# A change to a kernel

A Trainium2 kernel in raw Bass. Each change is traced through the code before it is run; then its result is given, and at the end why.

## The inputs

The reference program's inputs, by name, type and shape:

~~~text
x: float32 [64, 128, 256]
adj: float32 [128, 128]
L0_gnn_w_qkv: float32 [256, 768]
L0_gnn_w_proj: float32 [256, 256]
L0_gnn_b_proj: float32 [256]
L0_gnn_ln_gamma: float32 [256]
L0_gnn_ln_beta: float32 [256]
L1_gnn_w3_w: float32 [256, 512]
L1_gnn_w3_b: float32 [256]
L1_gnn_u3_w: float32 [256, 256]
L1_gnn_u3_b: float32 [256]
L1_gnn_w4_w: float32 [256, 512]
L1_gnn_w4_b: float32 [256]
L1_gnn_w5_w: float32 [256, 512]
L1_gnn_w5_b: float32 [256]
L1_gnn_u5_w: float32 [256, 256]
L1_gnn_u5_b: float32 [256]
L2_gnn_W: float32 [256, 256]
L2_gnn_a: float32 [512, 1]
L2_gnn_beta: float32 [1]
L3_gnn_Wq: float32 [256, 256]
L3_gnn_Wk: float32 [256, 256]
L3_gnn_Wv: float32 [256, 256]
~~~

## The kernel

This version passes the check below. Parts that the changes do not touch are left out, as marked.

~~~python
from contextlib import ExitStack
import concourse.bass as bass
from concourse import mybir
F32 = mybir.dt.float32
F32R = mybir.dt.float32r
F16 = mybir.dt.float16
ALU = mybir.AluOpType
ACT = mybir.ActivationFunctionType
AX_X = mybir.AxisListType.X
P = 128
HEADS = 8
LN_EPS = 1e-5
ALPHA = 0.2
STEPS = 3
GR = 2
GROUPS = range(4)
# ... lines 17 to 34 left out
        at = SHIFTS[g] * whole / len(GROUPS)
# ... lines 36 to 41 left out
IN_BANK = rises_of(
    [("t_ps", 1), ("qkv_ps", 3)] + GR * [("tile_ps", 2), ("score_ps", 1), ("pT_ps", 2), ("pv_ps", 1)]
# ... lines 44 to 47 left out
BY_SCALAR = rises_of(
# ... lines 49 to 55 left out
BY_VECTOR = rises_of(
    [("t_lo", 1), ("qkv_lod", 3)] + GR * [("max_step", 2), ("pT_lod", 2), ("o_step", 2)]
    + [("t_lo", 1), ("proj_done", 1), ("moment", 3), ("nmr_done", 1), ("scaled_done", 1), ("resid_done", 1),
       ("moment", 3), ("nmr_done", 1), ("h16_split", 1), ("h16_lod", 1), ("t_lo", 1)]
    + [e for t in range(STEPS) for e in ([("a_lod", 1), ("rh_step", 3), ("h_step", 3)]
                                         + ([("hs_hid", 1), ("hs_lod", 1), ("h16_lod", 1)] if t < STEPS - 1 else
                                            [("resid_done", 1), ("moment", 3)]))]
    + [("nmr_done", 1), ("t_lo", 1), ("s1_done", 1), ("gl_done", 1), ("edge_step", 4), ("einv_done", 1),
       ("eT_lod", 1), ("gp_done", 1), ("clip_done", 1), ("elu_done", 1), ("resid_done", 1), ("moment", 3),
       ("nmr_done", 1)]
    + [("t_lo", 1), ("tq_lod", 1), ("rel_done", 1), ("vv_lod", 1), ("rel_hid", 1), ("rel_lod", 1), ("ss_done", 1),
       ("resid_done", 1), ("moment", 3), ("nmr_done", 1)])
BY_POOL = rises_of([("xo_done", 1), ("xob_done", 1), ("rstd_done", 4), ("rn_done", 1), ("rstd_done", 1)])
class Rises:
# ... lines 70 to 75 stand in the diff
    def __init__(self, rises, name):
        self.rises = rises
# ... lines 78 to 87 stand in the diff
    HD = D // HEADS
    SCALE = float(HD) ** -0.5
    KC = D // P
    TRIPS = B // (GR * len(GROUPS))
    COLS = GR * N
    HW = HD + 1
    assert N == P and COLS == 256 and KC == 2 and B % (GR * len(GROUPS)) == 0
    with ExitStack() as ctx:
        def sb(name, shape, dt):
            return ctx.enter_context(nc.sbuf_tensor(name, shape, dt))
        def sem(name):
            return ctx.enter_context(nc.semaphore(name))
        def per_group(name, shape, dt):
            return [sb(f"{name}_{g}", shape, dt) for g in GROUPS]
# ... lines 102 to 109 left out
            return t.rearrange("p a b -> p (a b)")
        ident = sb("ident", [P, P], F32)
        ident16 = sb("ident16", [P, P], F16)
        ones = sb("ones", [P, 2], F32)
        gate_cell = sb("gate_cell", [P, 1], F32)
        neg_half = sb("neg_half", [P, GR], F32)
        adj_sb = sb("adj_sb", [P, N], F32)
        adjT16 = sb("adjT16", [P, N], F16)
        far_id = sb("far_id", [P, P], F16)
        far16 = sb("far16", [P, 4, N], F16)
        qkv_hi = sb("qkv_hi", [P, KC, 3 * D], F32R)
        qkv_lo = sb("qkv_lo", [P, KC, 3 * D], F32R)
        proj_hi = sb("proj_hi", [P, KC, D], F32R)
        proj_lo = sb("proj_lo", [P, KC, D], F32R)
        wt_hi = sb("wt_hi", [P, 6, KC, D], F32R)
        wt_lo = sb("wt_lo", [P, 6, KC, D], F32R)
        gat_hi = sb("gat_hi", [P, KC, D + 2], F32R)
        gat_lo = sb("gat_lo", [P, KC, D + 2], F32R)
        wa2_hi = sb("wa2_hi", [P, KC, P], F32R)
        wa2_lo = sb("wa2_lo", [P, KC, P], F32R)
# ... lines 130 to 210 left out
        in_bank = Rises(ctx, nc, "in_bank", IN_BANK)
        by_scalar = Rises(ctx, nc, "by_scalar", BY_SCALAR)
        by_vector = Rises(ctx, nc, "by_vector", BY_VECTOR)
        by_pool = Rises(ctx, nc, "by_pool", BY_POOL)
        x_loads = Rises(ctx, nc, "x_loads", ["x_loaded"] * 16)
        stores = Rises(ctx, nc, "stores", ["out_stored"] * 16)
        x_loaded = x_loads.kind("x_loaded")
        out_stored = stores.kind("out_stored")
        t_ps, t_hi, t_lo = in_bank.kind("t_ps"), by_scalar.kind("t_hi"), by_vector.kind("t_lo")
        qkv_ps, qkv_hid, qkv_lod = in_bank.kind("qkv_ps"), by_scalar.kind("qkv_hid"), by_vector.kind("qkv_lod")
        tile_ps = in_bank.kind("tile_ps")
        score_ps = in_bank.kind("score_ps")
        max_step = by_vector.kind("max_step")
        prob_done = by_scalar.kind("prob_done")
        pT_ps, pT_hid, pT_lod = in_bank.kind("pT_ps"), by_scalar.kind("pT_hid"), by_vector.kind("pT_lod")
        pv_ps = in_bank.kind("pv_ps")
        o_step = by_vector.kind("o_step")
        proj_ps, proj_done = in_bank.kind("proj_ps"), by_vector.kind("proj_done")
        xo_done = by_pool.kind("xo_done")
        xob_done = by_pool.kind("xob_done")
        scaled_done = by_vector.kind("scaled_done")
        resid_done = by_vector.kind("resid_done")
        moment = by_vector.kind("moment")
        rstd_done = by_pool.kind("rstd_done")
        nmr_done = by_vector.kind("nmr_done")
        norm_done = by_scalar.kind("norm_done")
        hT_done = by_scalar.kind("hT_done")
        h16_split = by_vector.kind("h16_split")
        h16_hid, h16_lod = by_scalar.kind("h16_hid"), by_vector.kind("h16_lod")
        a_ps, a_hid, a_lod = in_bank.kind("a_ps"), by_scalar.kind("a_hid"), by_vector.kind("a_lod")
        r_ps, r_done = in_bank.kind("r_ps"), by_scalar.kind("r_done")
        z_ps, z_done = in_bank.kind("z_ps"), by_scalar.kind("z_done")
        rh_step = by_vector.kind("rh_step")
        hv_ps, hv_done = in_bank.kind("hv_ps"), by_scalar.kind("hv_done")
        h_step = by_vector.kind("h_step")
        hs_hid, hs_lod = by_vector.kind("hs_hid"), by_vector.kind("hs_lod")
        hn_ps = in_bank.kind("hn_ps")
        gat_ps, s1_done, gb_done, gl_done = (in_bank.kind("gat_ps"), by_vector.kind("s1_done"),
                                             by_scalar.kind("gb_done"), by_vector.kind("gl_done"))
        s2_ps, s12_done = in_bank.kind("s2_ps"), by_scalar.kind("s12_done")
        edge_step = by_vector.kind("edge_step")
        eexp_done, einv_done = by_scalar.kind("eexp_done"), by_vector.kind("einv_done")
        eT_ps, eT_hid, eT_lod = in_bank.kind("eT_ps"), by_scalar.kind("eT_hid"), by_vector.kind("eT_lod")
        gp_ps, gp_done = in_bank.kind("gp_ps"), by_vector.kind("gp_done")
        clip_done, elu_exp, elu_done = (by_vector.kind("clip_done"), by_scalar.kind("elu_exp"),
                                        by_vector.kind("elu_done"))
        tq_ps, tq_hid, tq_lod = in_bank.kind("tq_ps"), by_scalar.kind("tq_hid"), by_vector.kind("tq_lod")
        rv_ps = in_bank.kind("rv_ps")
        vv_hid, vv_lod = by_scalar.kind("vv_hid"), by_vector.kind("vv_lod")
        rel_done, sq_done = by_vector.kind("rel_done"), by_scalar.kind("sq_done")
        rel_hid, rel_lod = by_vector.kind("rel_hid"), by_vector.kind("rel_lod")
        ss_ps, ss_done, rn_done = in_bank.kind("ss_ps"), by_vector.kind("ss_done"), by_pool.kind("rn_done")
        ov_ps = in_bank.kind("ov_ps")
        INNER, AFTER0, AFTER1, AFTER2, AFTER3 = range(5)
# ... lines 265 to 269 left out
        def issue(steps, trips, order, before=True, after=True):
# ... lines 271 to 304 left out
        ] + [
            (bias_raw[:, n, c:c + 1], v[c * P:(c + 1) * P].rearrange("(p a) -> p a", a=1))
            for n, v in enumerate((w3_b, w4_b, w5_b, u3_b, u5_b)) for c in range(KC)
# ... lines 308 to 310 left out
        def _(sp):
            def load(g, trip):
                sp.dma_start(x_in[g][:, :, :], x_rows[:, bass.ds(trip * (len(GROUPS) * GR) + g * GR, GR), :]) \
                    .then_inc(x_loaded[g], 16)
# ... lines 315 to 324 stand in the diff
                load(g, 0)
            for dst, src in loads:
# ... lines 327 to 333 stand in the diff
            pool.wait_ge(ident_made, 1)
# ... lines 335 to 337 left out
            nc.gpsimd.memset(ones[:, :], 1.0).then_inc(ident_made, 1)
            for g in GROUPS:
# ... lines 340 to 360 stand in the diff
                           "norm1": rsqrt_of(AFTER1), "norm2": rsqrt_of(AFTER2), "squares": squares,
                           "norm3": rsqrt_of(AFTER3)})
        @block.tensor
        def _(pe):
# ... lines 365 to 373 left out
            def transposed(g, b, src):
# ... lines 375 to 378 left out
                last.then_inc(t_ps[g], 1)
# ... lines 380 to 390 left out
            def rows_times(g, i, dst, w_hi, w_lo, start=True):
# ... lines 392 to 408 stand in the diff
                last.then_inc(qkv_ps[g], 1)
# ... lines 410 to 425 stand in the diff
                            last = nc.tensor.matmul(bank(g, j % 2)[:, q * N:(q + 1) * N], a[g][rows, c, at],
                                                    b[g][rows, c, at], start=False, stop=(n == 2),
                                                    skip_group_check=True)
                    if j < 2:
# ... lines 430 to 436 stand in the diff
                                                   prob[g][:, 4 * b + s, :], ident[:, :])
                    last.then_inc(pT_ps[g], 1)
# ... lines 439 to 474 stand in the diff
                            last = nc.tensor.matmul(chunked(bank(g, 1))[:, c, i * N:(i + 1) * N],
                                                    a[g][:, i, c * P:(c + 1) * P], adjT16[:, :],
# ... lines 477 to 514 stand in the diff
            def mixed_rows(g, b, done):
                for i in range(GR):
                    for n, (a, m) in enumerate(((eT_hi, g_hi), (eT_hi, g_lo), (eT_lo, g_hi))):
                        last = nc.tensor.matmul(bank(g, b)[:, i * D:(i + 1) * D], a[g][:, i, :],
# ... lines 519 to 547 stand in the diff
            srcs = [summed[0], summed[1], summed[2], square_raw[0], summed[3], square_raw[2]]
# ... lines 549 to 568 left out
        def _(act):
            def whole(t):
# ... lines 571 to 601 stand in the diff
                                                bias=neg_max[g][:, s:s + 1], scale=SCALE)
# ... lines 603 to 675 stand in the diff
                          "scores": scores, "weights": weights, "o_transpose": high_part(1, 1),
                          "inner_norm": normalised(INNER, temp), "norm0": normalised(AFTER0, feat),
                          "state_transpose": state_transpose, "neighbours": neighbours, "reset_gate": reset_gate,
                          "update_gate": update_gate, "new_value": new_value, "state_rows": state_rows,
                          "norm1": normalised(AFTER1, feat), "f2_transpose": high_part(3, 1), "features": features,
                          "edges": edges, "edge_exp": edge_exp, "edge_transpose": edge_transpose, "elu": elu,
                          "norm2": normalised(AFTER2, feat), "f3_transpose": high_part(4, 1), "fold": fold,
                          "relate": relate, "squares": squares, "norm3": normalised(AFTER3, out_sb)})
        @block.vector
        def _(dve):
# ... lines 686 to 691 left out
            dve.wait_ge(ident_made, 4 + 2 * len(GROUPS))
# ... lines 693 to 736 left out
            for g in GROUPS:
# ... lines 738 to 742 left out
            dve.wait_ge(prep_v, 44 + 2 * KC * len(GROUPS))
# ... lines 744 to 750 stand in the diff
            def moments(g, n, trip):
# ... lines 752 to 920 stand in the diff
                          "project": project, "inner_norm": shift(INNER), "rescale": rescale, "norm0": shift(AFTER0),
                          "state_transpose": state_transpose, "neighbours": neighbours, "reset_gate": reset_gate,
                          "new_value": new_value, "state_rows": state_rows, "norm1": shift(AFTER1),
                          "f2_transpose": low_part(3, 1), "features": features, "edges": edges,
                          "edge_transpose": edge_transpose, "edge_mix": edge_mix, "elu": elu, "norm2": shift(AFTER2),
                          "f3_transpose": low_part(4, 1), "fold": fold, "relate": relate, "squares": squares,
                          "relation_mix": relation_mix, "norm3": shift(AFTER3)})
# ... lines 928 to 950 left out
~~~

## The check

Each version is built for the chip and then run in the instruction-level simulator with its race detector on. The run must end, and the outputs must be finite and agree with the reference within bounds. A version can fail by a data race, a semaphore race, a deadlock, NaN or inf, wrong values, a read of memory that it has not written, or a refusal by the build. The simulator fills memory that was never written with NaN and refuses most reads of bytes that still belong to an earlier tile. The race detector takes semaphore waits and drains, with what follows from them, as order. Queue order serves between TensorE's matmuls and transposes, except in the row-tile case below; on another engine it does not order a compute instruction's write after an earlier compute instruction's read, whatever the distance. It also counts as data races, when nothing orders them, two engines on one PSUM bank and 32-partition quadrant, reads included; two matmuls from different row tiles of one tiling mode into one bank and quadrant; and two Pool instructions in which different Q7 cores both read or both write the same 16 partitions, the cores being counted from each operand's start partition. A wait on an engine's compute instruction covers its earlier compute instructions. Most reads of SBUF or PSUM bytes last written under another tensor's name are refused, padding included.

## Change 1, to the kernel above

~~~diff
--- before.py
+++ after.py
@@ -70,6 +70,8 @@
     def __init__(self, ctx, nc, name, order):
         self.sems = [ctx.enter_context(nc.semaphore(f"{name}_{g}")) for g in GROUPS]
         self.order = order
+    def head_start(self, g):
+        return 2 * g * len(self.order)
     def kind(self, name):
         return Kind(self, name)
 class Kind:
@@ -78,10 +80,10 @@
         self.places = [n + 1 for n, other in enumerate(rises.order) if other == name]
     def __getitem__(self, g):
         return self.rises.sems[g]
-    def at(self, trip, k):
+    def at(self, g, trip, k):
         per_trip = len(self.rises.order)
         place = self.places[k - 1] if k else self.places[-1] - per_trip
-        return trip * per_trip + place
+        return trip * per_trip + (place + self.rises.head_start(g))
 def gnn_stack_kernel(nc, x, adj, w_qkv, w_proj, b_proj, ln_gamma, ln_beta, w3_w, w3_b, u3_w, u3_b, w4_w, w4_b,
                      w5_w, w5_b, u5_w, u5_b, gat_w, gat_a, gat_beta, wq, wk, wv, out):
     B, N, D = x.shape
@@ -315,10 +317,10 @@
             def load_next(g, trip, _n):
                 if isinstance(trip, int) and trip == TRIPS - 1:
                     return
-                sp.wait_ge(xo_done[g], xo_done.at(trip, 1))
+                sp.wait_ge(xo_done[g], xo_done.at(g, trip, 1))
                 load(g, trip + 1)
             def norm3(g, trip, _n):
-                sp.wait_ge(norm_done[g], norm_done.at(trip, AFTER3 + 1))
+                sp.wait_ge(norm_done[g], norm_done.at(g, trip, AFTER3 + 1))
                 sp.dma_start(out_rows[:, bass.ds(trip * (len(GROUPS) * GR) + g * GR, GR), :], out_sb[g]) \
                     .then_inc(out_stored[g], 16)
             for g in GROUPS:
@@ -327,7 +329,7 @@
                 sp.dma_start(dst, src).then_inc(ld_weights, 16)
             program(sp, {"load_next": load_next, "norm3": norm3})
             for g in GROUPS:
-                sp.wait_ge(out_stored[g], out_stored.at(TRIPS, 0))
+                sp.wait_ge(out_stored[g], out_stored.at(g, TRIPS, 0))
         @block.gpsimd
         def _(pool):
             nc.gpsimd.memset(ident[:, :], 0.0).then_inc(ident_made, 1)
@@ -340,21 +342,21 @@
                 nc.gpsimd.memset(v_hi[g][:, :, :, HD:HW], 1.0).then_inc(ident_made, 1)
                 nc.gpsimd.memset(v_lo[g][:, :, :, HD:HW], 0.0).then_inc(ident_made, 1)
             def project(g, trip, _n):
-                pool.wait_ge(proj_done[g], proj_done.at(trip, 1))
+                pool.wait_ge(proj_done[g], proj_done.at(g, trip, 1))
                 nc.gpsimd.tensor_tensor(temp2[g], x_in[g][:, :, :], resid[g][:, :, :], ALU.add) \
                     .then_inc(xo_done[g], 1)
-                pool.wait_ge(xo_done[g], xo_done.at(trip, 1))
+                pool.wait_ge(xo_done[g], xo_done.at(g, trip, 1))
                 nc.gpsimd.tensor_tensor(temp2[g], temp2[g],
                                         lnbeta_row[:, :].unsqueeze(1).to_broadcast([P, GR, D]), ALU.add) \
                     .then_inc(xob_done[g], 1)
             def rsqrt_of(n):
                 def step(g, trip, _n):
-                    pool.wait_ge(moment[g], moment.at(trip, 3 * n + 3))
+                    pool.wait_ge(moment[g], moment.at(g, trip, 3 * n + 3))
                     nc.gpsimd.tensor_tensor(rstd[g][:, :], var_eps[g][:, :], neg_half[:, :], ALU.pow) \
                         .then_inc(rstd_done[g], 1)
                 return step
             def squares(g, trip, _n):
-                pool.wait_ge(ss_done[g], ss_done.at(trip, 1))
+                pool.wait_ge(ss_done[g], ss_done.at(g, trip, 1))
                 nc.gpsimd.tensor_tensor(rel_norm[g][:, :], sq_sum[g][:, :], neg_half[:, :], ALU.pow) \
                     .then_inc(rn_done[g], 1)
             program(pool, {"project": project, "inner_norm": rsqrt_of(INNER), "norm0": rsqrt_of(AFTER0),
@@ -392,17 +394,17 @@
                 return split_mm(dst, lambda k: fT_hi[g][:, k, i * P:(i + 1) * P],
                                 lambda k: fT_lo[g][:, k, i * P:(i + 1) * P], w_hi, w_lo, start, True, True)
             def x_transpose(g, trip, _n):
-                pe.wait_ge(x_loaded[g], x_loaded.at(trip, 16))
+                pe.wait_ge(x_loaded[g], x_loaded.at(g, trip, 16))
                 if not first(trip):
-                    pe.wait_ge(resid_done[g], resid_done.at(trip, 0))
+                    pe.wait_ge(resid_done[g], resid_done.at(g, trip, 0))
                 transposed(g, 0, x_in[g])
             def queries(g, trip, _n):
-                pe.wait_ge(t_lo[g], t_lo.at(trip, 1))
+                pe.wait_ge(t_lo[g], t_lo.at(g, trip, 1))
                 qkv_map(g, 1, 0).then_inc(qkv_ps[g], 1)
             def keys(g, trip, _n):
                 qkv_map(g, 0, D).then_inc(qkv_ps[g], 1)
             def values(g, trip, _n):
-                pe.wait_ge(qkv_lod[g], qkv_lod.at(trip, 1))
+                pe.wait_ge(qkv_lod[g], qkv_lod.at(g, trip, 1))
                 for i in range(GR):
                     last = rows_times(g, i, bank(g, 1)[:, i * D:(i + 1) * D], lambda k: qkv_hi[:, k, 2 * D:3 * D],
                                       lambda k: qkv_lo[:, k, 2 * D:3 * D], i == 0)
@@ -410,16 +412,16 @@
             def scores(g, trip, i):
                 at = slice(i * N, (i + 1) * N)
                 if i == 0:
-                    pe.wait_ge(qkv_lod[g], qkv_lod.at(trip, 3))
+                    pe.wait_ge(qkv_lod[g], qkv_lod.at(g, trip, 3))
                 else:
-                    pe.wait_ge(o_step[g], o_step.at(trip, 2 * i))
+                    pe.wait_ge(o_step[g], o_step.at(g, trip, 2 * i))
                 for b in range(2):
                     nc.tensor.matmul(bank(g, b), far_id[:, :], far16[:, :, :], start=True, stop=False,
                                      skip_group_check=True)
                 for j in range(4):
                     rows = slice(HD * j, HD * (j + 1))
                     if j >= 2:
-                        pe.wait_ge(tile_ps[g], tile_ps.at(trip, 2 * i + j - 1))
+                        pe.wait_ge(tile_ps[g], tile_ps.at(g, trip, 2 * i + j - 1))
                     for c in range(KC):
                         q = 2 * (j // 2) + c
                         for n, (a, b) in enumerate(((q_hi, k_hi), (q_hi, k_lo), (q_lo, k_hi))):
@@ -430,7 +432,7 @@
                         last.then_inc(tile_ps[g], 1)
                 last.then_inc(score_ps[g], 1)
             def weights(g, trip, i):
-                pe.wait_ge(prob_done[g], prob_done.at(trip, i + 1))
+                pe.wait_ge(prob_done[g], prob_done.at(g, trip, i + 1))
                 for b in range(2):
                     for s in range(4):
                         last = nc.tensor.transpose(bank(g, b)[:, s * N:(s + 1) * N],
@@ -439,36 +441,36 @@
             def mix(g, trip, i):
                 for s in range(HEADS):
                     if s % 4 == 0:
-                        pe.wait_ge(pT_lod[g], pT_lod.at(trip, 2 * i + s // 4 + 1))
+                        pe.wait_ge(pT_lod[g], pT_lod.at(g, trip, 2 * i + s // 4 + 1))
                     h = head_of(s)
                     dst = bank(g, 0)[:, h * HW:(h + 1) * HW]
                     for n, (a, b) in enumerate(((pT_hi, v_hi), (pT_hi, v_lo), (pT_lo, v_hi))):
                         last = nc.tensor.matmul(dst, a[g][:, s, :], b[g][:, i, h, :], start=(n == 0), stop=(n == 2))
                 last.then_inc(pv_ps[g], 1)
             def o_transpose(g, trip, _n):
-                pe.wait_ge(o_step[g], o_step.at(trip, 2 * GR))
+                pe.wait_ge(o_step[g], o_step.at(g, trip, 2 * GR))
                 transposed(g, 1, feat[g])
             def project(g, trip, _n):
-                pe.wait_ge(t_lo[g], t_lo.at(trip, 2))
+                pe.wait_ge(t_lo[g], t_lo.at(g, trip, 2))
                 for i in range(GR):
                     last = rows_times(g, i, bank(g, 0)[:, i * D:(i + 1) * D], lambda k: proj_hi[:, k, :],
                                       lambda k: proj_lo[:, k, :], i == 0)
                 last.then_inc(proj_ps[g], 1)
             def state_transpose(g, trip, _n):
-                pe.wait_ge(norm_done[g], norm_done.at(trip, AFTER0 + 1))
+                pe.wait_ge(norm_done[g], norm_done.at(g, trip, AFTER0 + 1))
                 transposed(g, 1, feat[g])
             def state_part(g, trip, t):
                 if t == 0:
-                    pe.wait_ge(t_lo[g], t_lo.at(trip, 3))
+                    pe.wait_ge(t_lo[g], t_lo.at(g, trip, 3))
                 else:
-                    pe.wait_ge(z_done[g], z_done.at(trip, t))
-                    pe.wait_ge(hs_lod[g], hs_lod.at(trip, t))
+                    pe.wait_ge(z_done[g], z_done.at(g, trip, t))
+                    pe.wait_ge(hs_lod[g], hs_lod.at(g, trip, t))
                 gate(g, 0, U3, fT_hi, fT_lo, True, False)
             def neighbours(g, trip, t):
                 if t == 0:
-                    pe.wait_ge(hT_done[g], hT_done.at(trip, 1))
+                    pe.wait_ge(hT_done[g], hT_done.at(g, trip, 1))
                 else:
-                    pe.wait_ge(h16_lod[g], h16_lod.at(trip, t + 1))
+                    pe.wait_ge(h16_lod[g], h16_lod.at(g, trip, t + 1))
                 for c in range(KC):
                     for i in range(GR):
                         for n, a in enumerate((h16_hi, h16_lo)):
@@ -477,38 +479,38 @@
                                                     start=(n == 0), stop=(n == 1))
                 last.then_inc(a_ps[g], 1)
             def reset_gate(g, trip, t):
-                pe.wait_ge(a_lod[g], a_lod.at(trip, t + 1))
+                pe.wait_ge(a_lod[g], a_lod.at(g, trip, t + 1))
                 gate(g, 0, W4, aT_hi, aT_lo, False, True).then_inc(r_ps[g], 1)
             def value_sums(g, trip, t):
                 gate(g, 1, W5, aT_hi, aT_lo, True, False)
             def update_gate(g, trip, t):
-                pe.wait_ge(r_done[g], r_done.at(trip, t + 1))
+                pe.wait_ge(r_done[g], r_done.at(g, trip, t + 1))
                 gate(g, 0, W34, aT_hi, aT_lo, False, True).then_inc(z_ps[g], 1)
             def new_value(g, trip, t):
-                pe.wait_ge(rh_step[g], rh_step.at(trip, 3 * t + 3))
+                pe.wait_ge(rh_step[g], rh_step.at(g, trip, 3 * t + 3))
                 gate(g, 1, U5, rh_hi, rh_lo, False, True).then_inc(hv_ps[g], 1)
             def state_rows(g, trip, t):
-                pe.wait_ge(h_step[g], h_step.at(trip, 3 * t + 3))
+                pe.wait_ge(h_step[g], h_step.at(g, trip, 3 * t + 3))
                 for i in range(GR):
                     for c in range(KC):
                         last = nc.tensor.transpose(bank(g, 1)[:, i * D + c * P:i * D + (c + 1) * P],
                                                    hT[g][:, c, i * N:(i + 1) * N], ident[:, :])
                 last.then_inc(hn_ps[g], 1)
             def f2_transpose(g, trip, _n):
-                pe.wait_ge(norm_done[g], norm_done.at(trip, AFTER1 + 1))
+                pe.wait_ge(norm_done[g], norm_done.at(g, trip, AFTER1 + 1))
                 transposed(g, 1, feat[g])
             def features(g, trip, _n):
-                pe.wait_ge(t_lo[g], t_lo.at(trip, 4))
+                pe.wait_ge(t_lo[g], t_lo.at(g, trip, 4))
                 for i in range(GR):
                     last = rows_times(g, i, bank(g, i)[:, 0:D + 2], lambda k: gat_hi[:, k, :],
                                       lambda k: gat_lo[:, k, :])
                 last.then_inc(gat_ps[g], 1)
             def edges(g, trip, _n):
-                pe.wait_ge(gl_done[g], gl_done.at(trip, 1))
+                pe.wait_ge(gl_done[g], gl_done.at(g, trip, 1))
                 split_mm(bank(g, 0)[:, 0:COLS], lambda k: wa2_hi[:, k, :], lambda k: wa2_lo[:, k, :],
                          lambda k: fT_hi[g][:, k, :], lambda k: fT_lo[g][:, k, :]).then_inc(s2_ps[g], 1)
             def edge_transpose(g, trip, _n):
-                pe.wait_ge(eexp_done[g], eexp_done.at(trip, 1))
+                pe.wait_ge(eexp_done[g], eexp_done.at(g, trip, 1))
                 for i in range(GR):
                     last = nc.tensor.transpose(bank(g, 1)[:, i * N:(i + 1) * N], edge2[g][:, i, :], ident[:, :])
                 last.then_inc(eT_ps[g], 1)
@@ -519,29 +521,29 @@
                                                 m[g][:, i, :], start=(n == 0), stop=(n == 2))
                 last.then_inc(done[g], 1)
             def edge_mix(g, trip, _n):
-                pe.wait_ge(eT_lod[g], eT_lod.at(trip, 1))
+                pe.wait_ge(eT_lod[g], eT_lod.at(g, trip, 1))
                 mixed_rows(g, 0, gp_ps)
             def f3_transpose(g, trip, _n):
-                pe.wait_ge(norm_done[g], norm_done.at(trip, AFTER2 + 1))
+                pe.wait_ge(norm_done[g], norm_done.at(g, trip, AFTER2 + 1))
                 transposed(g, 1, feat[g])
             def fold(g, trip, _n):
-                pe.wait_ge(t_lo[g], t_lo.at(trip, 5))
+                pe.wait_ge(t_lo[g], t_lo.at(g, trip, 5))
                 gate(g, 0, WM, fT_hi, fT_lo, True, True).then_inc(tq_ps[g], 1)
             def relate(g, trip, _n):
-                pe.wait_ge(tq_lod[g], tq_lod.at(trip, 1))
+                pe.wait_ge(tq_lod[g], tq_lod.at(g, trip, 1))
                 for i in range(GR):
                     last = rows_times(g, i, bank(g, i)[:, 0:3 * P], lambda k: mov_hi[g][:, k, i:i + 3, :],
                                       lambda k: mov_lo[g][:, k, i:i + 3, :])
                 last.then_inc(rv_ps[g], 1)
             def squares(g, trip, _n):
-                pe.wait_ge(sq_done[g], sq_done.at(trip, 1))
-                pe.wait_ge(vv_lod[g], vv_lod.at(trip, 1))
+                pe.wait_ge(sq_done[g], sq_done.at(g, trip, 1))
+                pe.wait_ge(vv_lod[g], vv_lod.at(g, trip, 1))
                 for i in range(GR):
                     last = nc.tensor.matmul(bank(g, 0)[:, 2 * i:2 * i + 2], edge2[g][:, i, :], ones[:, :],
                                             start=True, stop=True)
                 last.then_inc(ss_ps[g], 1)
             def relation_mix(g, trip, _n):
-                pe.wait_ge(rel_lod[g], rel_lod.at(trip, 1))
+                pe.wait_ge(rel_lod[g], rel_lod.at(g, trip, 1))
                 mixed_rows(g, 1, ov_ps)
             pe.wait_ge(ident_made, 4 + 2 * len(GROUPS))
             pe.wait_ge(prep_v, 5)
@@ -571,31 +573,31 @@
                 return t[:, :, :].rearrange("p a b -> p (a b)")
             def high_part(s, b):
                 def step(g, trip, _n):
-                    act.wait_ge(t_ps[g], t_ps.at(trip, s + 1))
+                    act.wait_ge(t_ps[g], t_ps.at(g, trip, s + 1))
                     nc.scalar.activation(whole(fT_hi[g]), bank(g, b), ACT.Copy).then_inc(t_hi[g], 1)
                 return step
             def normalised(n, dst):
                 def step(g, trip, _n):
-                    act.wait_ge(nmr_done[g], nmr_done.at(trip, n + 1))
+                    act.wait_ge(nmr_done[g], nmr_done.at(g, trip, n + 1))
                     for i in range(GR):
                         last = nc.scalar.activation(dst[g][:, i, :], resid[g][:, i, :], ACT.Identity,
                                                     scale=rstd[g][:, i:i + 1], bias=neg_mr[g][:, i:i + 1])
                     last.then_inc(norm_done[g], 1)
                 return step
             def queries(g, trip, _n):
-                act.wait_ge(qkv_ps[g], qkv_ps.at(trip, 1))
+                act.wait_ge(qkv_ps[g], qkv_ps.at(g, trip, 1))
                 nc.scalar.activation(whole(q_hi[g]), bank(g, 1), ACT.Copy).then_inc(qkv_hid[g], 1)
             def keys(g, trip, _n):
-                act.wait_ge(qkv_ps[g], qkv_ps.at(trip, 2))
+                act.wait_ge(qkv_ps[g], qkv_ps.at(g, trip, 2))
                 nc.scalar.activation(k_hi_flat[g], bank(g, 0), ACT.Copy).then_inc(qkv_hid[g], 1)
             def values(g, trip, _n):
-                act.wait_ge(qkv_ps[g], qkv_ps.at(trip, 3))
+                act.wait_ge(qkv_ps[g], qkv_ps.at(g, trip, 3))
                 nc.scalar.activation(v_hi[g][:, :, :, 0:HD], bank(g, 1).rearrange("p (i h d) -> p i h d", i=GR, h=HEADS),
                                      ACT.Copy).then_inc(qkv_hid[g], 1)
             def scores(g, trip, i):
-                act.wait_ge(max_step[g], max_step.at(trip, 2 * i + 2))
+                act.wait_ge(max_step[g], max_step.at(g, trip, 2 * i + 2))
                 if i == 0 and not first(trip):
-                    act.wait_ge(out_stored[g], out_stored.at(trip, 0))
+                    act.wait_ge(out_stored[g], out_stored.at(g, trip, 0))
                 for s in range(HEADS):
                     last = nc.scalar.activation(prob[g][:, s, :],
                                                 bank(g, s // 4)[:, (s % 4) * N:(s % 4 + 1) * N], ACT.Exp,
@@ -603,73 +605,73 @@
                 last.then_inc(prob_done[g], 1)
             def weights(g, trip, i):
                 for b in range(2):
-                    act.wait_ge(pT_ps[g], pT_ps.at(trip, 2 * i + b + 1))
+                    act.wait_ge(pT_ps[g], pT_ps.at(g, trip, 2 * i + b + 1))
                     nc.scalar.activation(pT_hi[g][:, 4 * b:4 * b + 4, :], bank(g, b), ACT.Copy) \
                         .then_inc(pT_hid[g], 1)
             def state_transpose(g, trip, _n):
-                act.wait_ge(t_ps[g], t_ps.at(trip, 3))
+                act.wait_ge(t_ps[g], t_ps.at(g, trip, 3))
                 nc.scalar.activation(whole(fT_hi[g]), bank(g, 1), ACT.Copy).then_inc(t_hi[g], 1)
                 nc.scalar.activation(flat(hT[g]), bank(g, 1), ACT.Copy).then_inc(hT_done[g], 1)
             def neighbours(g, trip, t):
-                act.wait_ge(a_ps[g], a_ps.at(trip, t + 1))
+                act.wait_ge(a_ps[g], a_ps.at(g, trip, t + 1))
                 nc.scalar.activation(whole(aT_hi[g]), bank(g, 1), ACT.Copy).then_inc(a_hid[g], 1)
             def reset_gate(g, trip, t):
-                act.wait_ge(r_ps[g], r_ps.at(trip, t + 1))
+                act.wait_ge(r_ps[g], r_ps.at(g, trip, t + 1))
                 for c in range(KC):
                     last = nc.scalar.activation(tr[g][:, c, :], chunked(bank(g, 0))[:, c, :], ACT.Tanh,
                                                 bias=bias_act[:, 1, c:c + 1], scale=0.5)
                 last.then_inc(r_done[g], 1)
             def update_gate(g, trip, t):
-                act.wait_ge(z_ps[g], z_ps.at(trip, t + 1))
+                act.wait_ge(z_ps[g], z_ps.at(g, trip, t + 1))
                 for c in range(KC):
                     last = nc.scalar.activation(tz[g][:, c, :], chunked(bank(g, 0))[:, c, :], ACT.Tanh,
                                                 bias=bias_act[:, 0, c:c + 1], scale=0.5)
                 last.then_inc(z_done[g], 1)
             def new_value(g, trip, t):
-                act.wait_ge(hv_ps[g], hv_ps.at(trip, t + 1))
+                act.wait_ge(hv_ps[g], hv_ps.at(g, trip, t + 1))
                 for c in range(KC):
                     last = nc.scalar.activation(rh[g][:, c, :], chunked(bank(g, 1))[:, c, :], ACT.Tanh,
                                                 bias=bias_act[:, 2, c:c + 1], scale=1.0)
                 last.then_inc(hv_done[g], 1)
             def state_rows(g, trip, t):
                 if t < STEPS - 1:
-                    act.wait_ge(hn_ps[g], hn_ps.at(trip, t + 1))
+                    act.wait_ge(hn_ps[g], hn_ps.at(g, trip, t + 1))
                     nc.scalar.activation(flat(h16_hi[g]), bank(g, 1), ACT.Copy).then_inc(h16_hid[g], 1)
             def features(g, trip, _n):
-                act.wait_ge(gat_ps[g], gat_ps.at(trip, 1))
+                act.wait_ge(gat_ps[g], gat_ps.at(g, trip, 1))
                 nc.scalar.activation(g_hi[g], both_banks(g)[:, :, 0:D], ACT.Copy)
                 nc.scalar.activation(temp[g], both_banks(g)[:, :, 0:D], ACT.Copy,
                                      scale=beta_col[:, 0:1]).then_inc(gb_done[g], 1)
             def edges(g, trip, _n):
-                act.wait_ge(s1_done[g], s1_done.at(trip, 1))
-                act.wait_ge(s2_ps[g], s2_ps.at(trip, 1))
+                act.wait_ge(s1_done[g], s1_done.at(g, trip, 1))
+                act.wait_ge(s2_ps[g], s2_ps.at(g, trip, 1))
                 for i in range(GR):
                     last = nc.scalar.activation(edge[g][:, i, :], bank(g, 0)[:, i * N:(i + 1) * N],
                                                 ACT.Identity, bias=s1[g][:, i:i + 1], scale=1.0)
                 last.then_inc(s12_done[g], 1)
             def edge_exp(g, trip, _n):
-                act.wait_ge(edge_step[g], edge_step.at(trip, 4))
+                act.wait_ge(edge_step[g], edge_step.at(g, trip, 4))
                 for i in range(GR):
                     last = nc.scalar.activation(edge2[g][:, i, :], edge2[g][:, i, :], ACT.Exp,
                                                 bias=e_max[g][:, i:i + 1], scale=1.0, accum_out=e_sum[g][:, i:i + 1])
                 last.then_inc(eexp_done[g], 1)
             def edge_transpose(g, trip, _n):
-                act.wait_ge(eT_ps[g], eT_ps.at(trip, 1))
+                act.wait_ge(eT_ps[g], eT_ps.at(g, trip, 1))
                 nc.scalar.activation(eT_hi[g], bank(g, 1)[:, 0:COLS].rearrange("p (i n) -> p i n", i=GR), ACT.Copy) \
                     .then_inc(eT_hid[g], 1)
             def elu(g, trip, _n):
-                act.wait_ge(clip_done[g], clip_done.at(trip, 1))
+                act.wait_ge(clip_done[g], clip_done.at(g, trip, 1))
                 nc.scalar.activation(temp2[g], temp2[g], ACT.Exp).then_inc(elu_exp[g], 1)
             def fold(g, trip, _n):
-                act.wait_ge(tq_ps[g], tq_ps.at(trip, 1))
+                act.wait_ge(tq_ps[g], tq_ps.at(g, trip, 1))
                 nc.scalar.activation(mov_hi[g][:, :, 0:4:3, :],
                                      bank(g, 0).rearrange("p (c q n) -> p c q n", c=KC, q=GR), ACT.Copy) \
                     .then_inc(tq_hid[g], 1)
             def relate(g, trip, _n):
-                act.wait_ge(rv_ps[g], rv_ps.at(trip, 1))
+                act.wait_ge(rv_ps[g], rv_ps.at(g, trip, 1))
                 nc.scalar.activation(g_hi[g], banked_values(g), ACT.Copy).then_inc(vv_hid[g], 1)
             def squares(g, trip, _n):
-                act.wait_ge(rel_done[g], rel_done.at(trip, 1))
+                act.wait_ge(rel_done[g], rel_done.at(g, trip, 1))
                 nc.scalar.activation(edge2[g], edge[g], ACT.Square).then_inc(sq_done[g], 1)
             act.wait_ge(prep_done, 1)
             program(act, {"x_transpose": high_part(0, 0), "queries": queries, "keys": keys, "values": values,
@@ -744,7 +746,7 @@
             v.memset(a_junk[:, 0:1], 0.0).then_inc(prep_done, 1)
             def low_part(s, b):
                 def step(g, trip, _n):
-                    dve.wait_ge(t_hi[g], t_hi.at(trip, s + 1))
+                    dve.wait_ge(t_hi[g], t_hi.at(g, trip, s + 1))
                     v.tensor_tensor(whole(fT_lo[g]), bank(g, b), f32(whole(fT_hi[g])), ALU.subtract) \
                         .then_inc(t_lo[g], 1)
                 return step
@@ -752,169 +754,169 @@
                 for i in range(GR):
                     last = v.bn_stats(stats[g][:, i, :], resid[g][:, i, :])
                 last.then_inc(moment[g], 1)
-                dve.wait_ge(moment[g], moment.at(trip, 3 * n + 1))
+                dve.wait_ge(moment[g], moment.at(g, trip, 3 * n + 1))
                 v.memset(gate_cell[:, :], 0.0)
                 for i in range(GR):
                     last = v.bn_aggr(mean_var[g][:, i, :], stats[g][:, i, :])
                 last.then_inc(moment[g], 1)
-                dve.wait_ge(moment[g], moment.at(trip, 3 * n + 2))
+                dve.wait_ge(moment[g], moment.at(g, trip, 3 * n + 2))
                 v.tensor_scalar(var_eps[g][:, :], mean_var[g][:, :, 1], LN_EPS, None, ALU.add).then_inc(moment[g], 1)
             def shift(n):
                 def step(g, trip, _n):
-                    dve.wait_ge(rstd_done[g], rstd_done.at(trip, n + 1))
+                    dve.wait_ge(rstd_done[g], rstd_done.at(g, trip, n + 1))
                     v.scalar_tensor_tensor(neg_mr[g][:, :], mean_var[g][:, :, 0], -1.0, rstd[g][:, :], ALU.mult,
                                            ALU.mult).then_inc(nmr_done[g], 1)
                 return step
             def queries(g, trip, _n):
-                dve.wait_ge(qkv_hid[g], qkv_hid.at(trip, 1))
+                dve.wait_ge(qkv_hid[g], qkv_hid.at(g, trip, 1))
                 v.tensor_tensor(whole(q_lo[g]), bank(g, 1), whole(q_hi[g]), ALU.subtract).then_inc(qkv_lod[g], 1)
             def keys(g, trip, _n):
-                dve.wait_ge(qkv_hid[g], qkv_hid.at(trip, 2))
+                dve.wait_ge(qkv_hid[g], qkv_hid.at(g, trip, 2))
                 v.tensor_tensor(k_lo_flat[g], bank(g, 0), k_hi_flat[g], ALU.subtract).then_inc(qkv_lod[g], 1)
             def values(g, trip, _n):
-                dve.wait_ge(qkv_hid[g], qkv_hid.at(trip, 3))
+                dve.wait_ge(qkv_hid[g], qkv_hid.at(g, trip, 3))
                 v.tensor_tensor(v_lo[g][:, :, :, 0:HD], bank(g, 1).rearrange("p (i h d) -> p i h d", i=GR, h=HEADS),
                                 v_hi[g][:, :, :, 0:HD], ALU.subtract).then_inc(qkv_lod[g], 1)
             def scores(g, trip, i):
-                dve.wait_ge(score_ps[g], score_ps.at(trip, i + 1))
+                dve.wait_ge(score_ps[g], score_ps.at(g, trip, i + 1))
                 v.tensor_reduce(row_max[g][:, :], both_banks(g).rearrange("p b (q m) -> p (b q) m", q=4),
                                 AX_X, ALU.max).then_inc(max_step[g], 1)
-                dve.wait_ge(max_step[g], max_step.at(trip, 2 * i + 1))
+                dve.wait_ge(max_step[g], max_step.at(g, trip, 2 * i + 1))
                 v.tensor_scalar(neg_max[g][:, :], row_max[g][:, :], -SCALE, None, ALU.mult).then_inc(max_step[g], 1)
             def weights(g, trip, i):
                 for b in range(2):
-                    dve.wait_ge(pT_hid[g], pT_hid.at(trip, 2 * i + b + 1))
+                    dve.wait_ge(pT_hid[g], pT_hid.at(g, trip, 2 * i + b + 1))
                     v.tensor_tensor(pT_lo[g][:, 4 * b:4 * b + 4, :], bank(g, b).rearrange("p (s m) -> p s m", s=4),
                                     pT_hi[g][:, 4 * b:4 * b + 4, :], ALU.subtract).then_inc(pT_lod[g], 1)
             def mix(g, trip, i):
                 pv = bank(g, 0)[:, 0:HEADS * HW].rearrange("p (h d) -> p h d", h=HEADS)
-                dve.wait_ge(pv_ps[g], pv_ps.at(trip, i + 1))
+                dve.wait_ge(pv_ps[g], pv_ps.at(g, trip, i + 1))
                 v.reciprocal(inv_sum[g][:, :], pv[:, :, HD]).then_inc(o_step[g], 1)
-                dve.wait_ge(o_step[g], o_step.at(trip, 2 * i + 1))
+                dve.wait_ge(o_step[g], o_step.at(g, trip, 2 * i + 1))
                 v.tensor_tensor(feat[g][:, i, :].rearrange("p (h d) -> p h d", h=HEADS), pv[:, :, 0:HD],
                                 inv_sum[g][:, :].unsqueeze(2).to_broadcast([P, HEADS, HD]), ALU.mult) \
                     .then_inc(o_step[g], 1)
             def project(g, trip, _n):
-                dve.wait_ge(proj_ps[g], proj_ps.at(trip, 1))
+                dve.wait_ge(proj_ps[g], proj_ps.at(g, trip, 1))
                 v.tensor_tensor(resid[g][:, :, :], bank(g, 0).rearrange("p (i d) -> p i d", i=GR),
                                 bproj_row[:, :].unsqueeze(1).to_broadcast([P, GR, D]), ALU.add) \
                     .then_inc(proj_done[g], 1)
-                dve.wait_ge(proj_done[g], proj_done.at(trip, 1))
+                dve.wait_ge(proj_done[g], proj_done.at(g, trip, 1))
                 moments(g, INNER, trip)
             def rescale(g, trip, _n):
-                dve.wait_ge(norm_done[g], norm_done.at(trip, INNER + 1))
+                dve.wait_ge(norm_done[g], norm_done.at(g, trip, INNER + 1))
                 v.tensor_tensor(temp[g], temp[g], gamma_row[:, :].unsqueeze(1).to_broadcast([P, GR, D]), ALU.mult) \
                     .then_inc(scaled_done[g], 1)
-                dve.wait_ge(scaled_done[g], scaled_done.at(trip, 1))
-                dve.wait_ge(xob_done[g], xob_done.at(trip, 1))
+                dve.wait_ge(scaled_done[g], scaled_done.at(g, trip, 1))
+                dve.wait_ge(xob_done[g], xob_done.at(g, trip, 1))
                 v.tensor_tensor(resid[g][:, :, :], temp[g], temp2[g], ALU.add).then_inc(resid_done[g], 1)
-                dve.wait_ge(resid_done[g], resid_done.at(trip, 1))
+                dve.wait_ge(resid_done[g], resid_done.at(g, trip, 1))
                 moments(g, AFTER0, trip)
             def state_transpose(g, trip, _n):
-                dve.wait_ge(norm_done[g], norm_done.at(trip, AFTER0 + 1))
+                dve.wait_ge(norm_done[g], norm_done.at(g, trip, AFTER0 + 1))
                 v.tensor_copy(h16_hi[g], feat[g][:, :, :]).then_inc(h16_split[g], 1)
-                dve.wait_ge(h16_split[g], h16_split.at(trip, 1))
+                dve.wait_ge(h16_split[g], h16_split.at(g, trip, 1))
                 v.tensor_tensor(h16_lo[g], feat[g][:, :, :], h16_hi[g], ALU.subtract).then_inc(h16_lod[g], 1)
-                dve.wait_ge(hT_done[g], hT_done.at(trip, 1))
+                dve.wait_ge(hT_done[g], hT_done.at(g, trip, 1))
                 v.tensor_tensor(whole(fT_lo[g]), flat(hT[g]), f32(whole(fT_hi[g])), ALU.subtract) \
                     .then_inc(t_lo[g], 1)
             def neighbours(g, trip, t):
-                dve.wait_ge(a_hid[g], a_hid.at(trip, t + 1))
+                dve.wait_ge(a_hid[g], a_hid.at(g, trip, t + 1))
                 v.tensor_tensor(whole(aT_lo[g]), bank(g, 1), f32(whole(aT_hi[g])), ALU.subtract) \
                     .then_inc(a_lod[g], 1)
             def reset_gate(g, trip, t):
-                dve.wait_ge(r_done[g], r_done.at(trip, t + 1))
+                dve.wait_ge(r_done[g], r_done.at(g, trip, t + 1))
                 v.scalar_tensor_tensor(flat(rh[g]), flat(tr[g]), 1.0, flat(hT[g]), ALU.add, ALU.mult) \
                     .then_inc(rh_step[g], 1)
-                dve.wait_ge(rh_step[g], rh_step.at(trip, 3 * t + 1))
+                dve.wait_ge(rh_step[g], rh_step.at(g, trip, 3 * t + 1))
                 v.tensor_copy(whole(rh_hi[g]), flat(rh[g])).then_inc(rh_step[g], 1)
-                dve.wait_ge(rh_step[g], rh_step.at(trip, 3 * t + 2))
+                dve.wait_ge(rh_step[g], rh_step.at(g, trip, 3 * t + 2))
                 v.tensor_tensor(whole(rh_lo[g]), flat(rh[g]), f32(whole(rh_hi[g])), ALU.subtract) \
                     .then_inc(rh_step[g], 1)
             def new_value(g, trip, t):
-                dve.wait_ge(hv_done[g], hv_done.at(trip, t + 1))
+                dve.wait_ge(hv_done[g], hv_done.at(g, trip, t + 1))
                 v.tensor_tensor(flat(tr[g]), flat(rh[g]), flat(hT[g]), ALU.subtract).then_inc(h_step[g], 1)
-                dve.wait_ge(h_step[g], h_step.at(trip, 3 * t + 1))
+                dve.wait_ge(h_step[g], h_step.at(g, trip, 3 * t + 1))
                 v.scalar_tensor_tensor(flat(tr[g]), flat(tz[g]), 1.0, flat(tr[g]), ALU.add, ALU.mult) \
                     .then_inc(h_step[g], 1)
-                dve.wait_ge(h_step[g], h_step.at(trip, 3 * t + 2))
+                dve.wait_ge(h_step[g], h_step.at(g, trip, 3 * t + 2))
                 v.scalar_tensor_tensor(flat(hT[g]), flat(tr[g]), 0.5, flat(hT[g]), ALU.mult, ALU.add) \
                     .then_inc(h_step[g], 1)
                 if t < STEPS - 1:
-                    dve.wait_ge(h_step[g], h_step.at(trip, 3 * t + 3))
+                    dve.wait_ge(h_step[g], h_step.at(g, trip, 3 * t + 3))
                     v.tensor_copy(whole(fT_hi[g]), flat(hT[g])).then_inc(hs_hid[g], 1)
-                    dve.wait_ge(hs_hid[g], hs_hid.at(trip, t + 1))
+                    dve.wait_ge(hs_hid[g], hs_hid.at(g, trip, t + 1))
                     v.tensor_tensor(whole(fT_lo[g]), flat(hT[g]), f32(whole(fT_hi[g])), ALU.subtract) \
                         .then_inc(hs_lod[g], 1)
             def state_rows(g, trip, t):
                 if t < STEPS - 1:
-                    dve.wait_ge(h16_hid[g], h16_hid.at(trip, t + 1))
+                    dve.wait_ge(h16_hid[g], h16_hid.at(g, trip, t + 1))
                     v.tensor_tensor(flat(h16_lo[g]), bank(g, 1), flat(h16_hi[g]), ALU.subtract) \
                         .then_inc(h16_lod[g], 1)
                 else:
-                    dve.wait_ge(hn_ps[g], hn_ps.at(trip, STEPS))
+                    dve.wait_ge(hn_ps[g], hn_ps.at(g, trip, STEPS))
                     v.tensor_tensor(whole(resid[g]), bank(g, 1), whole(feat[g]), ALU.add).then_inc(resid_done[g], 1)
-                    dve.wait_ge(resid_done[g], resid_done.at(trip, 2))
+                    dve.wait_ge(resid_done[g], resid_done.at(g, trip, 2))
                     moments(g, AFTER1, trip)
             def features(g, trip, _n):
-                dve.wait_ge(gb_done[g], gb_done.at(trip, 1))
+                dve.wait_ge(gb_done[g], gb_done.at(g, trip, 1))
                 v.tensor_copy(s1[g][:, :], both_banks(g)[:, :, D]).then_inc(s1_done[g], 1)
                 v.tensor_tensor(g_lo[g], both_banks(g)[:, :, 0:D], f32(g_hi[g]), ALU.subtract).then_inc(gl_done[g], 1)
             def edges(g, trip, _n):
-                dve.wait_ge(s12_done[g], s12_done.at(trip, 1))
+                dve.wait_ge(s12_done[g], s12_done.at(g, trip, 1))
                 v.scalar_tensor_tensor(edge2[g], edge[g], ALPHA, edge[g], ALU.mult, ALU.max).then_inc(edge_step[g], 1)
-                dve.wait_ge(edge_step[g], edge_step.at(trip, 1))
+                dve.wait_ge(edge_step[g], edge_step.at(g, trip, 1))
                 v.tensor_tensor(edge2[g], edge2[g], adj_rows(GR), ALU.mult).then_inc(edge_step[g], 1)
-                dve.wait_ge(edge_step[g], edge_step.at(trip, 2))
+                dve.wait_ge(edge_step[g], edge_step.at(g, trip, 2))
                 v.tensor_reduce(e_inv[g][:, :], edge2[g], AX_X, ALU.max).then_inc(edge_step[g], 1)
-                dve.wait_ge(edge_step[g], edge_step.at(trip, 3))
+                dve.wait_ge(edge_step[g], edge_step.at(g, trip, 3))
                 v.tensor_scalar(e_max[g][:, :], e_inv[g][:, :], -1.0, None, ALU.mult).then_inc(edge_step[g], 1)
             def edge_transpose(g, trip, _n):
-                dve.wait_ge(eexp_done[g], eexp_done.at(trip, 1))
+                dve.wait_ge(eexp_done[g], eexp_done.at(g, trip, 1))
                 v.reciprocal(e_inv[g][:, :], e_sum[g][:, :]).then_inc(einv_done[g], 1)
-                dve.wait_ge(eT_hid[g], eT_hid.at(trip, 1))
+                dve.wait_ge(eT_hid[g], eT_hid.at(g, trip, 1))
                 v.tensor_tensor(eT_lo[g], bank(g, 1)[:, 0:COLS].rearrange("p (i n) -> p i n", i=GR),
                                 f32(eT_hi[g]), ALU.subtract).then_inc(eT_lod[g], 1)
             def edge_mix(g, trip, _n):
-                dve.wait_ge(einv_done[g], einv_done.at(trip, 1))
-                dve.wait_ge(gp_ps[g], gp_ps.at(trip, 1))
+                dve.wait_ge(einv_done[g], einv_done.at(g, trip, 1))
+                dve.wait_ge(gp_ps[g], gp_ps.at(g, trip, 1))
                 for i in range(GR):
                     last = v.scalar_tensor_tensor(temp[g][:, i, :], bank(g, 0)[:, i * D:(i + 1) * D],
                                                   e_inv[g][:, i:i + 1], temp[g][:, i, :], ALU.mult, ALU.add)
                 last.then_inc(gp_done[g], 1)
-                dve.wait_ge(gp_done[g], gp_done.at(trip, 1))
+                dve.wait_ge(gp_done[g], gp_done.at(g, trip, 1))
                 v.tensor_scalar(temp2[g], temp[g], 0.0, None, ALU.min).then_inc(clip_done[g], 1)
             def elu(g, trip, _n):
-                dve.wait_ge(elu_exp[g], elu_exp.at(trip, 1))
+                dve.wait_ge(elu_exp[g], elu_exp.at(g, trip, 1))
                 v.scalar_tensor_tensor(temp[g], temp[g], 0.0, temp2[g], ALU.max, ALU.add).then_inc(elu_done[g], 1)
-                dve.wait_ge(elu_done[g], elu_done.at(trip, 1))
+                dve.wait_ge(elu_done[g], elu_done.at(g, trip, 1))
                 v.scalar_tensor_tensor(resid[g][:, :, :], temp[g], -1.0, feat[g][:, :, :], ALU.add, ALU.add) \
                     .then_inc(resid_done[g], 1)
-                dve.wait_ge(resid_done[g], resid_done.at(trip, 3))
+                dve.wait_ge(resid_done[g], resid_done.at(g, trip, 3))
                 moments(g, AFTER2, trip)
             def fold(g, trip, _n):
-                dve.wait_ge(tq_hid[g], tq_hid.at(trip, 1))
+                dve.wait_ge(tq_hid[g], tq_hid.at(g, trip, 1))
                 v.tensor_tensor(mov_lo[g][:, :, 0:4:3, :], bank(g, 0).rearrange("p (c q n) -> p c q n", c=KC, q=GR),
                                 f32(mov_hi[g][:, :, 0:4:3, :]), ALU.subtract).then_inc(tq_lod[g], 1)
             def relate(g, trip, _n):
-                dve.wait_ge(vv_hid[g], vv_hid.at(trip, 1))
+                dve.wait_ge(vv_hid[g], vv_hid.at(g, trip, 1))
                 v.tensor_tensor(edge[g], banked_relations(g), adj_rows(GR), ALU.mult).then_inc(rel_done[g], 1)
                 v.tensor_tensor(g_lo[g], banked_values(g), f32(g_hi[g]), ALU.subtract).then_inc(vv_lod[g], 1)
-                dve.wait_ge(rel_done[g], rel_done.at(trip, 1))
+                dve.wait_ge(rel_done[g], rel_done.at(g, trip, 1))
                 v.tensor_copy(eT_hi[g], edge[g]).then_inc(rel_hid[g], 1)
-                dve.wait_ge(rel_hid[g], rel_hid.at(trip, 1))
+                dve.wait_ge(rel_hid[g], rel_hid.at(g, trip, 1))
                 v.tensor_tensor(eT_lo[g], edge[g], f32(eT_hi[g]), ALU.subtract).then_inc(rel_lod[g], 1)
             def squares(g, trip, _n):
-                dve.wait_ge(ss_ps[g], ss_ps.at(trip, 1))
+                dve.wait_ge(ss_ps[g], ss_ps.at(g, trip, 1))
                 v.tensor_copy(sq_sum[g][:, :], bank(g, 0)[:, 0:2 * GR:2]).then_inc(ss_done[g], 1)
             def relation_mix(g, trip, _n):
-                dve.wait_ge(rn_done[g], rn_done.at(trip, 1))
-                dve.wait_ge(ov_ps[g], ov_ps.at(trip, 1))
+                dve.wait_ge(rn_done[g], rn_done.at(g, trip, 1))
+                dve.wait_ge(ov_ps[g], ov_ps.at(g, trip, 1))
                 for i in range(GR):
                     last = v.scalar_tensor_tensor(resid[g][:, i, :], bank(g, 1)[:, i * D:(i + 1) * D],
                                                   rel_norm[g][:, i:i + 1], feat[g][:, i, :], ALU.mult, ALU.add)
                 last.then_inc(resid_done[g], 1)
-                dve.wait_ge(resid_done[g], resid_done.at(trip, 4))
+                dve.wait_ge(resid_done[g], resid_done.at(g, trip, 4))
                 moments(g, AFTER3, trip)
             program(dve, {"x_transpose": low_part(0, 0), "queries": queries, "keys": keys, "values": values,
                           "scores": scores, "weights": weights, "mix": mix, "o_transpose": low_part(1, 1),
~~~

### Trace

1. The diff, hunk by hunk.
- `Rises` gains `head_start(g)`, which returns `2 * g * len(self.order)`.
- `Kind.at` takes `g` first and returns `trip * per_trip + (place + self.rises.head_start(g))`.
- SP: the waits on `xo_done`, `norm_done` and the last `out_stored` use the new form.
- Pool: waits on `proj_done`, `xo_done`, `moment`, `ss_done`.
- TensorE: waits on `x_loaded`, `resid_done`, `t_lo`, `qkv_lod`, `o_step`, `tile_ps`, `prob_done`, `pT_lod` and on to `rel_lod`.
- ScalarE: waits on `t_ps`, `nmr_done`, `qkv_ps` and on to `rel_done`, and `out_stored`.
- VectorE: waits on `t_hi`, `moment`, `rstd_done` and on to `ov_ps`.
- No buffer, bank, shape, operand or `then_inc` changes.

2. The arithmetic of the new target. For g=0, `head_start` is 0, so every target of group 0 is as before. For g=1, 2, 3 it is 2, 4, 6 times the rises in one trip. `BY_POOL` has 1+1+4+1+1 = 8 entries, so the shifts there are 16, 32, 48. `x_loads` and `stores` have 16 entries, so the shifts are 32, 64, 96. `BY_VECTOR` sums as 4 + 12 + 8 + 7 + (10 + 10 + 11) + 18 + 12 = 92, so its shifts are 184, 368, 552. These are ordinary constants added to a target that already holds `trip * per_trip`. If `trip` is a loop value, the sum in parentheses is still a plain integer. Nothing here is malformed for the builder on the printed lines.

3. Are all call sites converted? Every `.at(` printed on an added line has `g` first, and `g` is a parameter of each step function, of `moments`, or of the loop `for g in GROUPS:` in SP. `moments(g, n, trip)` and the closures `high_part`, `normalised`, `shift`, `rsqrt_of` get `g` in their inner `step`. The printed context shows no call with the old arguments. The left-out lines 265 to 304 hold `issue`, which the diff leaves alone; no `.at` there is visible and none is assumed.

4. Question: do the semaphores of groups 1 to 3 ever receive the head start? `Rises.__init__` creates one semaphore per group with `nc.semaphore(f"{name}_{g}")` and nothing more. The diff adds no `then_inc` and no write of a start value. The unprinted lines are the same in both versions. In the version that passes, targets were `trip * per_trip + place`, for instance 16 for the first `x_loaded[1]`, and were the correct ones against the increments that exist. A hidden offset of 32 would have let the first x_transpose of group 1 through before its load landed, a data race that the passing version does not have. So the semaphores start at 0 and only the targets move.

5. Group 1, first trip, on TensorE. `x_transpose` runs `pe.wait_ge(x_loaded[g], x_loaded.at(g, trip, 16))`, which is 0*16 + 16 + 32 = 48. SP issues `load(g, 0)` for each group, whose `.then_inc(x_loaded[g], 16)` brings `x_loaded_1` to 16. Reaching 48 needs two more loads of that group.

6. Can SP supply them? `load_next` waits `xo_done[1]` at 0*8 + 1 + 16 = 17 (taking xo_done as the first place in the Pool list; any other place only raises the number), then issues `load(g, trip + 1)`. `by_pool_1` is raised only by Pool steps of group 1. The first of these, `project`, waits `proj_done[1]` at its place plus 184. `proj_done` follows VectorE's `project` of group 1, which waits on `proj_ps[1]`, a rise of TensorE's group 1 work.

7. Closing the cycle: TensorE's first group 1 step waits for 48 on `x_loaded_1`; that needs SP's second load; SP needs Pool's group 1 count of 17; Pool needs VectorE; VectorE needs TensorE's group 1 rises, which lie behind the blocked wait. Every link is a wait on the queue of one engine, and a blocked wait stops what follows on that engine. No line outside the cycle raises `x_loaded_1`: its only printed increment is in `load`.

8. Could group 0 unlock it? Group 0 raises only the semaphores indexed `[0]`. Its targets are unchanged, so it runs until TensorE meets the first group 1 wait. If the order in the left-out `program` puts group 0 steps later on the queue, group 0 stalls as well. Group 1 cannot pass under any order.

9. Middle and last trips, and the end. Even with work somehow done, group 3 would need `out_stored[3]` at TRIPS*16 + 96 in SP's final loop, while TRIPS stores give TRIPS*16 at most. The last wait is out of reach by 96. Groups 1 and 2 are short by 32 and 64 there. So a run that reached the end would also never finish.

10. Could another fault come first? Could a looser wait let a read pass early? All shifts are zero or positive, so each wait is at least as strict as before; where it is met, it covers what it covered. No new access exists, so no race, no unwritten read and no bank conflict can be added before the stall. The targets, at most 552 above the old ones, are not shown to pass any limit.

11. Weighing. The targets of groups 1 to 3 are moved up by 2g trips of rises while no producer gives those rises. The Trainium skill's page on debugging hangs names an unsatisfiable set of semaphore waits as a usual cause of a kernel hang, and this is such a set on every schedule, beginning with TensorE waiting for 48 on `x_loaded_1` that stops at 16. The forecast is a deadlock.

Verdict before the run: it deadlocks (chance of passing: 2 in 100).

### Result

The version deadlocked.

~~~text
DeadlockException: Deadlock detected!
simulate(): machine quiescent with 69 timeline(s) still parked — deadlock:
  core 0 I-11501: parked on SemWait { wait: SyncWait { sync_type: semaphore, id: 111, ant_name: Some("by_scalar_2"), wait_mode: sem_ge_imm, wait_value: Some(169), wait_reg: None }, receive_overhead_ns: 7 }
  core 0 I-250: parked on SemWait { wait: SyncWait { sync_type: semaphore, id: 113, ant_name: Some("by_vector_0"), wait_mode: sem_ge_imm, wait_value: Some(27), wait_reg: None }, receive_overhead_ns: 35 }
[cut]
~~~

## Trying a fix

Steps 4 to 7 found this fault: `head_start` lifts targets that nothing raises. The cut message agrees: 169 on `by_scalar_2` is likely 4*42 + 1, and 27 on `by_vector_0` is an unshifted third `moment`. Every shifted semaphore needs its head start paid; Pool's setup can pay it.

~~~diff
--- before.py
+++ after.py
@@ -325,4 +325,5 @@
                     .then_inc(out_stored[g], 16)
             for g in GROUPS:
+                sp.wait_ge(ident_made, 4 + 2 * len(GROUPS))
                 load(g, 0)
             for dst, src in loads:
@@ -341,4 +342,8 @@
             for g in GROUPS:
                 nc.gpsimd.memset(v_hi[g][:, :, :, HD:HW], 1.0).then_inc(ident_made, 1)
+                for rises in (in_bank, by_scalar, by_vector, by_pool, x_loads, stores):
+                    for n in range(rises.head_start(g)):
+                        nc.gpsimd.memset(v_lo[g][:, :, :, HD:HW], 0.0).then_inc(rises.sems[g], 1)
+                        pool.wait_ge(rises.sems[g], n + 1)
                 nc.gpsimd.memset(v_lo[g][:, :, :, HD:HW], 0.0).then_inc(ident_made, 1)
             def project(g, trip, _n):
~~~

Each semaphore of groups 1 to 3 gets exactly `head_start(g)` rises, so every target again matches its old event. Pool waits after each memset, which orders the repeated writes to `v_lo`. The full `ident_made` count covers these rises for TensorE and VectorE, and now for SP before its first load. The risks are the thousands of added Pool instructions and a left-out setup line that makes Pool depend on SP. A pass is likely. Chance of passing: 83 in 100.

The patched version passed the check.

The run confirms the paid head starts; it was not made on a chip. The patch cures the deadlock but adds order: SP waits for Pool's whole setup before any first load, group 0's too, giving up that overlap. Neither that wait nor the wait after each memset was tested alone. "An unshifted third `moment`" is false: place 27 is the sixth, the last of `AFTER0`. The forecast's doubt about Pool's setup rests on left-out lines.

## Why change 1 failed

The deciding rule comes from the code: a wait ends only if the increments that exist can reach its target. Before the change `at` had no `head_start` term, so each target matched the rises that its own group's work gives, starting from 0.

The Trainium skill's hang page lists unsatisfiable waits, so a chip would hang too. The skill also wants a DMA semaphore to be 0 at first DMA use, which the patched `x_loads` and `stores` semaphores of groups 1 to 3 are not.

The trace in hindsight. The forecast was right. Steps 4 and 7 decided it. Recounts agree: 92 and 8 rises, 48 and 17 as targets, shifts of 32, 64 and 96. One statement rests on left-out lines. Step 8's "runs until TensorE meets the first group 1 wait", repeated in step 11's "beginning with TensorE waiting for 48", guesses the order of `program`; the printed message names group 2, and its rest is cut. The `then_inc` calls of the printed ScalarE steps give 42 rises in a trip, so the 169 on `by_scalar_2` is one above group 2's head start of 168.

To carry over. When a change adds an offset to the targets of semaphore waits, find, group by group, increments that bring each such semaphore to its new target and that do not themselves depend on the wait.
